# A change to a kernel

A Trainium2 kernel in Tile for eight cores. Each change is traced through the code before it is run; then its result is given, and at the end why.

## The inputs

From the reference program:

~~~python
kernel_name = 'mk_adaln_d1_jaxref_r8_816e53'
~~~

The reference program's inputs, by name, type and shape, before any split over the cores:

~~~text
L0_attn_x: bfloat16 [32, 256, 128]
L0_attn_W_q: bfloat16 [128, 1024]
L0_attn_W_k: bfloat16 [128, 1024]
L0_attn_W_v: bfloat16 [128, 1024]
L0_attn_W_gate: bfloat16 [128, 1024]
L0_attn_b_gate: bfloat16 [1024]
L0_attn_W_o: bfloat16 [1024, 128]
L0_ffn_shared_gate: bfloat16 [256, 128]
L0_ffn_shared_up: bfloat16 [256, 128]
L0_ffn_shared_down: bfloat16 [128, 256]
L0_ffn_gate_w: bfloat16 [8, 128, 256]
L0_ffn_up_w: bfloat16 [8, 128, 256]
L0_ffn_down_w: bfloat16 [8, 256, 128]
L0_ffn_router_w: bfloat16 [8, 128]
L0_ffn_routing_bias: bfloat16 [8]
L0_c: bfloat16 [32, 128]
L0_wmod: bfloat16 [128, 768]
~~~

## The kernel

This version passes the check below.

~~~python
import contextlib
import concourse.bass as bass
from concourse import mybir
BF = mybir.dt.bfloat16
HF = mybir.dt.float16
F32 = mybir.dt.float32
F32R = mybir.dt.float32r
U32 = mybir.dt.uint32
ACT = mybir.ActivationFunctionType
OP = mybir.AluOpType
CORES = ("core_a", "core_b", "hbm")
def input_shard_spec():
    return {"L0_attn_x": (CORES, None, None), "L0_c": (CORES, None)}
def kernel(tc, ins, outs):
    nc = tc.nc
    out = outs[0]
    NB, T, D = 4, 256, 128
    NT = NB * 2
    NTOK = NB * T
    HP = 8
    NE = 9
    with contextlib.ExitStack() as ctx:
        const = ctx.enter_context(tc.sbuf_pool(name="const", bufs=1))
        work = ctx.enter_context(tc.sbuf_pool(name="work", bufs=2))
        order = ctx.enter_context(contextlib.ExitStack())
        order.enter_context(tc.manual_schedule(engines={mybir.EngineType.PE, mybir.EngineType.Activation}))
        early_ctx = ctx.enter_context(contextlib.ExitStack())
        early = early_ctx.enter_context(tc.sbuf_pool(name="early", bufs=1))
        dram = ctx.enter_context(tc.tile_pool(name="dram", bufs=1, space=bass.MemoryType.DRAM))
        c_sb = const.tile([NB, D], BF, name="c_sb")
        nc.scalar.dma_start(out=c_sb[:], in_=ins["L0_c"][:, :])
        x_sb = const.tile([128, NB, 2, D], BF, name="x_sb")
        nc.sync.dma_start(out=x_sb[:], in_=ins["L0_attn_x"].rearrange("b (p n) d -> p b n d", n=2))
        wmod = early.tile([128, 768], BF, name="wmod")
        nc.scalar.dma_start(out=wmod[:], in_=ins["L0_wmod"][:, :])
        def load(name, shape, src, pool=early):
            t = pool.tile(shape, BF, name=name)
            nc.sync.dma_start(out=t[:], in_=src)
            return t
        bgz = early.tile([128, 1024], BF, name="bgz")
        wg = load("wg", [128, 1024], ins["L0_attn_W_gate"][:, :])
        for j in range(4):
            nc.sync.dma_start(out=bgz[32 * j:32 * j + 1, :], in_=ins["L0_attn_b_gate"].rearrange("(o f) -> o f", o=1))
        wv = load("wv", [128, 1024], ins["L0_attn_W_v"][:, :])
        wq = load("wq", [128, 1024], ins["L0_attn_W_q"][:, :])
        wk = load("wk", [128, 1024], ins["L0_attn_W_k"][:, :])
        wo = load("wo", [128, HP, D], ins["L0_attn_W_o"].rearrange("(n p) d -> p n d", p=128), const)
        sg_n = load("sg_n", [128, 2, D], ins["L0_ffn_shared_gate"].rearrange("(n p) h -> p n h", p=128))
        su_n = load("su_n", [128, 2, D], ins["L0_ffn_shared_up"].rearrange("(n p) h -> p n h", p=128))
        sd_n = load("sd_n", [128, 256], ins["L0_ffn_shared_down"][:, :])
        rw_n = load("rw_n", [8, D], ins["L0_ffn_router_w"][:, :])
        rb = const.tile([128, 8], BF, name="rb")
        nc.sync.dma_start(out=rb[:], in_=ins["L0_ffn_routing_bias"].rearrange("(o f) -> o f", o=1).to_broadcast([128, 8]))
        gw = const.tile([128, NE, 256], BF, name="gw")
        nc.sync.dma_start(out=gw[:, 0:8, :], in_=ins["L0_ffn_gate_w"].rearrange("e h i -> h e i"))
        uw = const.tile([128, NE, 256], BF, name="uw")
        nc.sync.dma_start(out=uw[:, 0:8, :], in_=ins["L0_ffn_up_w"].rearrange("e h i -> h e i"))
        dw = const.tile([128, NE, 2, D], BF, name="dw")
        nc.sync.dma_start(out=dw[:, 0:8, :, :], in_=ins["L0_ffn_down_w"].rearrange("e (n p) h -> p e n h", p=128))
        ones_f = const.tile([128, 128], F32, name="ones_f")
        nc.vector.memset(ones_f[:], 1.0)
        mhalf = const.tile([128, 4], F32, name="mhalf")
        nc.vector.memset(mhalf[:], -0.5)
        row1 = const.tile([128, 128], HF, name="row1")
        nc.vector.memset(row1[:], 1.0)
        def tri(t, n, op):
            nc.gpsimd.affine_select(out=t, in_=ones_f[0:n, 0:n], pattern=[[1, n]], compare_op=op, fill=0.0, base=0,
                                    channel_multiplier=-1)
        ident4 = const.tile([NB, NB], F32, name="ident4")
        tri(ident4[:], NB, OP.is_equal)
        ident = const.tile([128, 128], HF, name="ident")
        tri(ident[:], 128, OP.is_equal)
        mask = const.tile([128, 3, 128], HF, name="mask")
        tri(mask[:, 0, :], 128, OP.is_ge)
        tri(mask[:, 1, :], 128, OP.is_ge)
        nc.vector.memset(mask[:, 2, :], 1.0)
        tneg = const.tile([128, 128], HF, name="tneg")
        nc.gpsimd.tensor_scalar(out=tneg[:], in0=mask[:, 0, :], scalar1=1.0, scalar2=None, op0=OP.subtract)
        identb = const.tile([128, 128], BF, name="identb")
        nc.gpsimd.tensor_copy(identb[:], ident[:])
        iota8 = const.tile([128, 8], F32, name="iota8")
        nc.gpsimd.iota(iota8[:], pattern=[[1, 8]], base=0, channel_multiplier=0, allow_small_or_imprecise_dtypes=True)
        def ln(src, n, tag, act_slots):
            st = work.tile([128, n, 6], F32, name=f"st{tag}{n}")
            mv = work.tile([128, n, 2], F32, name=f"mv{tag}{n}")
            for i in range(n):
                nc.vector.bn_stats(out=st[:, i, :], in_=src(i))
            for i in range(n):
                nc.vector.bn_aggr(out=mv[:, i, :], in_=st[:, i, :])
            rstd = work.tile([128, n], F32, name=f"rstd{tag}{n}")
            var = work.tile([128, n], F32, name=f"var{tag}{n}")
            nc.vector.tensor_scalar(out=var[:], in0=mv[:, :, 1], scalar1=1e-5, scalar2=None, op0=OP.add)
            nc.gpsimd.tensor_tensor(out=rstd[:], in0=var[:], in1=mhalf[:, 0:n], op=OP.pow)
            xn = work.tile([128, n, D], HF, name=f"xn{tag}{n}", bufs=1 if (tag, n) == ("b", 4) else 2)
            if act_slots:
                nb = work.tile([128, n], F32, name=f"nb{tag}{n}")
                nc.vector.scalar_tensor_tensor(out=nb[:], in0=mv[:, :, 0], scalar=-1.0, in1=rstd[:], op0=OP.mult, op1=OP.mult)
            for i in range(n):
                if i in act_slots:
                    nc.scalar.activation(xn[:, i, :], src(i), ACT.Identity, scale=rstd[:, i:i + 1], bias=nb[:, i:i + 1])
                else:
                    nc.vector.tensor_scalar(out=xn[:, i, :], in0=src(i), scalar1=mv[:, i, 0:1], scalar2=rstd[:, i:i + 1],
                                            op0=OP.subtract, op1=OP.mult)
            return xn
        hT = early.tile([128, NTOK], HF, name="hT")
        L = early.tile([128, NT, 1024], HF, name="L")
        v = const.tile([128, NT, 1024], HF, name="v")
        qt = const.tile([128, HP, NTOK], F32R, name="qt")
        kt = const.tile([128, HP, NTOK], F32R, name="kt")
        warm = v[:, 0, 0:512]
        nc.vector.memset(warm, 0.0)
        modT = const.tile([128, 6, NB], F32, name="modT")
        ca1 = const.tile([128, NB], F32, name="ca1")
        cb1 = const.tile([128, NB], F32, name="cb1")
        gab = const.tile([128, 2, NB, D], F32, name="gab")
        wog = const.tile([128, NB, HP, D], HF, name="wog")
        rwT = const.tile([128, 8], BF, name="rwT")
        oT01 = const.tile([128, 2, HP, 256], HF, name="oT01")
        oTs = [oT01[:, 0], oT01[:, 1]] + [const.tile([128, HP, 256], HF, name=f"oT{b}")[:] for b in (2, 3)]
        def mask_all(dst, src):
            nc.gpsimd.affine_select(out=dst, in_=src, pattern=[[0, 2], [1, 128]], compare_op=OP.is_ge, fill=0.0,
                                    base=0, channel_multiplier=-1)
        def scores(b, hp, dst):
            t0 = b * 256
            for h in range(2):
                r = slice(h * 64, h * 64 + 64)
                o3 = dst(h).rearrange("p (a f) -> p a f", a=3)
                nc.tensor.matmul(o3[:, 0:3:2, :], lhsT=kt[r, hp, t0:t0 + 128], rhs=qt[r, hp, t0:t0 + 256], start=True, stop=True)
                nc.tensor.matmul(o3[:, 1, :], lhsT=kt[r, hp, t0 + 128:t0 + 256], rhs=qt[r, hp, t0 + 128:t0 + 256],
                                 start=True, stop=True)
        def attend(b, hp, sc, po):
            for h in range(2):
                c0 = hp * 128 + h * 64
                s3 = sc[:, h, :].rearrange("p (a f) -> p a f", a=3)
                nc.tensor.matmul(po[h * 64:h * 64 + 64, :], lhsT=v[:, 2 * b, c0:c0 + 64], rhs=s3[:, 0:3:2, :],
                                 start=True, stop=False)
                nc.tensor.matmul(po[h * 64:h * 64 + 64, 128:256], lhsT=v[:, 2 * b + 1, c0:c0 + 64], rhs=s3[:, 1, :],
                                 start=False, stop=True)
        def masked_scores(b, hp):
            ps = [pA.tile([128, 512], F32, name="ps", tag="A") for h in range(2)]
            scores(b, hp, lambda h: ps[h][:, 0:384])
            sc = work.tile([128, 2, 384], HF, name="sc", bufs=6)
            for h in range(2):
                if h == 0:
                    sf = work.tile([128, 256], F32, name="sf", bufs=3)
                    nc.scalar.copy(sf[:], ps[h][:, 0:256])
                    nc.scalar.copy(sc[:, h, 256:384], ps[h][:, 256:384])
                    mask_all(sc[:, h, 0:256].rearrange("p (a t) -> p a t", a=2), sf[:].rearrange("p (a t) -> p a t", a=2))
                else:
                    nc.vector.tensor_tensor(out=sc[:, h, :], in0=ps[h][:, 0:384], in1=mask4, op=OP.mult)
            return sc
        mask4 = mask[:].rearrange("p a t -> p (a t)")
        pA = ctx.enter_context(tc.psum_pool(name="pA", bufs=6))
        pB = ctx.enter_context(tc.psum_pool(name="pB", bufs=2))
        if True:
            def spin(n):
                for _ in range(n):
                    pw_ = pA.tile([128, 512], F32, name="pw_", tag="A")
                    nc.tensor.matmul(pw_[:], lhsT=warm[:, 0:128], rhs=warm, start=True, stop=True)
            cs = const.tile([NB, D], F32, name="cs")
            nc.scalar.activation(cs[:], c_sb[:], ACT.Silu)
            wmod32 = early.tile([128, 768], F32, name="wmod32")
            nc.gpsimd.tensor_copy(wmod32[:, 0:256], wmod[:, 0:256])
            spin(5)
            pct = pA.tile([128, 512], F32, name="pct", tag="A")
            nc.tensor.transpose(pct[:, 0:NB], cs[:], ident4[:])
            csT = const.tile([128, NB], F32, name="csT")
            nc.scalar.copy(csT[:], pct[:, 0:NB])
            pre = work.tile([1, 1], F32, name="pre")
            nc.scalar.activation(pre[:], csT[0:1, 0:1], ACT.Softplus)
            spin(2)
            def mod_part(js, plus, pname):
                pmod = pA.tile([128, 512], F32, name="pmod", tag="A")
                for j in js:
                    nc.tensor.matmul(pmod[:, j * NB:(j + 1) * NB], lhsT=wmod32[:, j * 128:(j + 1) * 128], rhs=csT[:],
                                     start=True, stop=True)
                nc.scalar.copy(modT[:, js[0], :], pmod[:, js[0] * NB:(js[0] + 1) * NB])
                nc.scalar.activation(plus[:], pmod[:, js[1] * NB:(js[1] + 1) * NB], ACT.Identity, bias=1.0)
            mod_part((0, 1), ca1, "a")
            def zv(bz, bv):
                halves = [slice(n * 512, (n + 1) * 512) for n in range(2)]
                pz = {}
                for j in range(4):
                    t, n = j // 2, j % 2
                    if bz is not None:
                        i = 2 * bz + t
                        pz[j] = pA.tile([128, 512], F32, name="pz", tag="A")
                        nc.tensor.matmul(pz[j][:], lhsT=hT[:, i * 128:(i + 1) * 128], rhs=wg[:, halves[n]], start=True, stop=False)
                    if bv is not None:
                        i = 2 * bv + t
                        pv = pB.tile([128, 512], F32, name="pv", tag="B")
                        nc.tensor.matmul(pv[:], lhsT=hT[:, i * 128:(i + 1) * 128], rhs=wv[:, halves[n]], start=True, stop=True)
                        nc.vector.tensor_copy(v[:, i, halves[n]], pv[:])
                if bz is not None:
                    for j in range(4):
                        r = slice(32 * j, 32 * j + 1)
                        nc.tensor.matmul(pz[j][:], lhsT=row1[r, :], rhs=bgz[r, halves[j % 2]], start=False, stop=True,
                                         tile_position=(32 * j, 0))
                    for j in range(4):
                        nc.scalar.activation(L[:, 2 * bz + j // 2, halves[j % 2]], pz[j][:], ACT.Softplus, scale=-1.0)
            def hts(bp, xn, nspin):
                for j in range(2):
                    b = bp * 2 + j
                    spin(nspin)
                    pt = pA.tile([128, 2, 128], HF, name="pt", tag="A")
                    for i in range(2):
                        nc.tensor.transpose(pt[:, i, :], xn[:, j * 2 + i, :], ident[:])
                    hv = hT[:, b * 256:(b + 1) * 256].rearrange("d (p i) -> d i p", i=2)
                    if j == 0:
                        nc.scalar.activation(hv, pt[:], ACT.Identity, scale=ca1[:, b:b + 1], bias=modT[:, 0, b:b + 1])
                    else:
                        nc.vector.tensor_scalar(out=hv, in0=pt[:], scalar1=ca1[:, b:b + 1], scalar2=modT[:, 0, b:b + 1],
                                                op0=OP.mult, op1=OP.add)
            xns = [ln(lambda i: x_sb[:, bp * 2 + i // 2, i % 2, :], 4, "a", (1, 3)) for bp in range(2)]
            hts(0, xns[0], 3)
            hts(1, xns[1], 1)
            nc.scalar.copy(wmod32[:, 256:768], wmod[:, 256:768])
            zv(0, None)
            order.close()
            order.enter_context(tc.manual_schedule(engines={mybir.EngineType.PE}))
            zv(1, 0)
            pg = pA.tile([128, 512], F32, name="pg", tag="A")
            for gi, j in ((0, 2), (1, 5)):
                nc.tensor.matmul(pg[0:NB, gi * 128:(gi + 1) * 128], lhsT=csT[:], rhs=wmod32[:, j * 128:(j + 1) * 128],
                                 start=True, stop=True)
            hs = early.tile([NB, 256], F32, name="hs")
            nc.vector.tensor_scalar(out=hs[:], in0=pg[0:NB, 0:256], scalar1=0.0, scalar2=0.5, op0=OP.is_ge, op1=OP.subtract)
            mag = early.tile([NB, 256], F32, name="mag")
            nc.vector.tensor_tensor(out=mag[:], in0=pg[0:NB, 0:256], in1=hs[:], op=OP.mult)
            nc.vector.tensor_scalar(out=mag[:], in0=mag[:], scalar1=4.0, scalar2=0.5, op0=OP.mult, op1=OP.max)
            nc.vector.tensor_tensor(out=mag[:], in0=mag[:], in1=hs[:], op=OP.mult)
            gd = dram.tile([2, NB, D], F32, name="gd")
            nc.scalar.dma_start(out=gd[:].rearrange("g b d -> b g d"), in_=mag[:].rearrange("b (g d) -> b g d", g=2))
            nc.sync.dma_start(out=gab[:], in_=gd[:].unsqueeze(0).to_broadcast([128, 2, NB, D]))
            for b in range(NB):
                nc.gpsimd.tensor_tensor(out=wog[:, b], in0=wo[:], in1=gab[:, 0, b, :].unsqueeze(1).to_broadcast([128, HP, D]),
                                        op=OP.mult)
            mod_part((3, 4), cb1, "b")
            zv(2, None)
            zv(3, 1)
            zv(None, 2)
            def decay(hp):
                ch = slice(hp * 128, (hp + 1) * 128)
                es = []
                for n in range(2):
                    pa = pA.tile([128, 4, 128], F32, name="pa", tag="A")
                    for i in range(4):
                        nc.tensor.matmul(pa[:, i, :], lhsT=L[:, n * 4 + i, ch], rhs=(tneg[:] if i % 2 == 0 else mask[:, 0, :]),
                                         start=True, stop=True)
                    eq = early.tile([128, 512], F32, name="eq", bufs=3)
                    ek = early.tile([128, 512], F32, name="ek", bufs=3)
                    nc.scalar.activation(eq[:], pa[:].rearrange("p i t -> p (i t)"), ACT.Exp, scale=-1.0)
                    nc.scalar.activation(ek[:], pa[:].rearrange("p i t -> p (i t)"), ACT.Exp)
                    es.append((eq, ek))
                return es
            def qk(hp, es):
                ch = slice(hp * 128, (hp + 1) * 128)
                for n in range(2):
                    cols = slice(n * 512, (n + 1) * 512)
                    for w_, e_, dst in ((wq, es[n][0], qt), (wk, es[n][1], kt)):
                        pq = pA.tile([128, 512], F32, name="pq", tag="A")
                        nc.tensor.matmul(pq[:], lhsT=w_[:, ch], rhs=hT[:, cols], start=True, stop=True)
                        nc.vector.tensor_tensor(out=dst[:, hp, cols], in0=pq[:], in1=e_[:], op=OP.mult)
            def early_scores(hp):
                return [masked_scores(b, hp) for b in range(2)]
            def early_attend(hp, scs):
                po = pB.tile([128, 2, 256], F32, name="po", tag="B")
                for b in range(2):
                    attend(b, hp, scs[b], po[:, b, :])
                nc.scalar.copy(oT01[:, :, hp, :], po[:])
            SC = {}
            def att_scores(n):
                SC[n] = [masked_scores(2 + n // 4, (n % 4) * 2 + hi) for hi in range(2)]
            def att(n):
                if n < 8:
                    att_scores(n)
                late_attend(2 + (n - 1) // 4, (n - 1) % 4, SC[n - 1])
            def late_attend(b, hq, scs):
                po = pB.tile([128, 2, 256], F32, name="po", tag="B")
                for hi in range(2):
                    attend(b, hq * 2 + hi, scs[hi], po[:, hi, :])
                nc.scalar.copy(oTs[b][:, hq * 2:hq * 2 + 2, :], po[:])
            def shared_weights():
                for src, dst in ((sg_n, gw), (su_n, uw)):
                    pw = pA.tile([128, 1024], BF, name="pw", tag="A")
                    for n in range(2):
                        nc.tensor.transpose(pw[:, n * 128:(n + 1) * 128], src[:, n, :], identb[:])
                    nc.scalar.copy(dst[:, 8, :], pw[:, 0:256])
                pw = pA.tile([128, 1024], BF, name="pw", tag="A")
                for n in range(2):
                    nc.tensor.transpose(pw[:, n * 128:(n + 1) * 128], sd_n[:, n * 128:(n + 1) * 128], identb[:])
                nc.tensor.transpose(pw[:, 256:264], rw_n[:], identb[0:8, 0:8])
                nc.scalar.copy(dw[:, 8, :, :], pw[:, 0:256].rearrange("p (n h) -> p n h", n=2))
                nc.scalar.copy(rwT[:], pw[:, 256:264])
            E = {0: decay(0)}
            zv(None, 3)
            S = {}
            for hp in range(HP):
                if hp + 1 < HP:
                    E[hp + 1] = decay(hp + 1)
                qk(hp, E[hp])
                if hp >= 2:
                    early_attend(hp - 2, S[hp - 2])
                if hp >= 1:
                    S[hp - 1] = early_scores(hp - 1)
                if hp == 0:
                    shared_weights()
                if hp == HP - 1:
                    dummy = work.tile([1, 1], F32, name="dummy")
                    nc.scalar.activation(dummy[:], E[HP - 1][1][1][0:1, 0:1], ACT.Silu)
            S[HP - 1] = early_scores(HP - 1)
            early_attend(HP - 2, S[HP - 2])
            att_scores(0)
            early_attend(HP - 1, S[HP - 1])
        early_ctx.close()
        late = ctx.enter_context(tc.sbuf_pool(name="late", bufs=2, reuse_waits="tile"))
        X2, H2T, H2W, WT, XN = {}, {}, {}, {}, {}
        PY = {}
        def proj(bs, k):
            if k == 0:
                PY[bs] = pA.tile([128, 2 * len(bs), 128], F32, name="py", tag="A")
            py = PY[bs]
            b, i = bs[k // 2], k % 2
            nc.tensor.matmul(py[:, k, :], lhsT=identb[:], rhs=x_sb[:, b, i, :], start=True, stop=False)
            for hp in range(HP):
                nc.tensor.matmul(py[:, k, :], lhsT=oTs[b][:, hp, :].rearrange("c (p i) -> c i p", i=2)[:, i, :],
                                 rhs=wog[:, b, hp, :], start=False, stop=(hp == HP - 1))
        def chain0(bs):
            n = 2 * len(bs)
            x2 = work.tile([128, n, D], F32, name=f"x2_{bs[0]}", bufs=1)
            nc.scalar.copy(x2[:], PY[bs][:])
            for j, b in enumerate(bs):
                X2[b] = x2[:, 2 * j:2 * j + 2, :]
            XN[bs] = ln(lambda i: x2[:, i, :], n, "b", ())
        def chain1(bs):
            n = 2 * len(bs)
            pt = pA.tile([128, n, 128], HF, name="pt2", tag="A")
            for i in range(n):
                nc.tensor.transpose(pt[:, i, :], XN[bs][:, i, :], ident[:])
            h2T = work.tile([128, len(bs), 256], HF, name=f"h2T{bs[0]}", bufs=1)
            for j, b in enumerate(bs):
                nc.scalar.activation(h2T[:, j, :], pt[:, 2 * j:2 * j + 2, :].rearrange("p i t -> p (i t)"), ACT.Identity,
                                     scale=cb1[:, b:b + 1], bias=modT[:, 3, b:b + 1])
                H2T[b] = h2T[:, j, :]
        def chain2(bs):
            n = 2 * len(bs)
            pr = pA.tile([128, n, 8], F32, name="pr", tag="A")
            for k in range(n):
                nc.tensor.matmul(pr[:, k, :], lhsT=H2T[bs[k // 2]][:, (k % 2) * 128:(k % 2 + 1) * 128], rhs=rwT[:],
                                 start=True, stop=True)
            lg = work.tile([128, n, 8], F32, name=f"lg{n}", bufs=4 // n)
            nc.vector.tensor_tensor(out=lg[:], in0=pr[:], in1=rb[:].unsqueeze(1).to_broadcast([128, n, 8]), op=OP.add)
            nc.vector.tensor_scalar(out=lg[:], in0=lg[:], scalar1=1e-30, scalar2=None, op0=OP.add)
            sl = work.tile([128, n, 8], F32, name=f"sl{n}", bufs=4 // n)
            nc.scalar.activation(sl[:], lg[:], ACT.Silu)
            rl = work.tile([128, n, 8], F32, name=f"rl{n}", bufs=4 // n)
            nc.vector.reciprocal(rl[:], lg[:])
            probs = work.tile([128, n, 8], F32, name=f"probs{n}", bufs=4 // n)
            nc.vector.tensor_tensor(out=probs[:], in0=sl[:], in1=rl[:], op=OP.mult)
            top = work.tile([128, n, 8], F32, name=f"top{n}", bufs=4 // n)
            idx = work.tile([128, n, 8], U32, name=f"idx{n}", bufs=4 // n)
            for i in range(n):
                nc.vector.max(out=top[:, i, :], in_=probs[:, i, :])
            for i in range(n):
                nc.vector.max_index(out=idx[:, i, :], in_max=top[:, i, :], in_values=probs[:, i, :])
            ssum = work.tile([128, n], F32, name=f"ssum{n}")
            nc.vector.tensor_tensor(out=ssum[:], in0=top[:, :, 0], in1=top[:, :, 1], op=OP.add)
            rs = work.tile([128, n], F32, name=f"rs{n}")
            nc.vector.reciprocal(rs[:], ssum[:])
            idf = work.tile([128, n, 2], F32, name=f"idf{n}")
            nc.vector.tensor_copy(idf[:], idx[:, :, 0:2])
            s2 = work.tile([128, n, 2], F32, name=f"s2{n}")
            nc.vector.tensor_tensor(out=s2[:], in0=top[:, :, 0:2], in1=rs[:].unsqueeze(2).to_broadcast([128, n, 2]), op=OP.mult)
            wr = work.tile([128, 2 * n, 8], F32, name=f"wr{n}", bufs=4 // n)
            nc.vector.tensor_tensor(out=wr[:], in0=iota8[:].unsqueeze(1).to_broadcast([128, 2 * n, 8]),
                                    in1=idf[:].rearrange("p i j -> p (i j)").unsqueeze(2).to_broadcast([128, 2 * n, 8]), op=OP.is_equal)
            nc.vector.tensor_tensor(out=wr[:], in0=wr[:],
                                    in1=s2[:].rearrange("p i j -> p (i j)").unsqueeze(2).to_broadcast([128, 2 * n, 8]), op=OP.mult)
            wtok = work.tile([128, n, 8], HF, name=f"wtok{bs[0]}", bufs=1)
            w4 = wr[:].rearrange("p (i j) e -> p i j e", j=2)
            nc.vector.tensor_tensor(out=wtok[:], in0=w4[:, :, 0, :], in1=w4[:, :, 1, :], op=OP.add)
            for j, b in enumerate(bs):
                WT[b] = wtok[:, 2 * j:2 * j + 2, :]
        def chain3(b, fast):
            wtok, h2T = WT[b], H2T[b]
            h2w = late.tile([128, 8, 256], HF, name="h2w")
            H2W[b] = h2w
            if not fast:
                pwt = pA.tile([8, 2, 128], HF, name="pwt", tag="A")
                for i in range(2):
                    nc.tensor.transpose(pwt[:, i, :], wtok[:, i, :], ident[:])
                wt = work.tile([8, 256], HF, name="wt")
                nc.scalar.copy(wt[:], pwt[:].rearrange("p i t -> p (i t)"))
                wd = dram.tile([8, 256], HF, name=f"wd{b}")
                nc.sync.dma_start(out=wd[:], in_=wt[:])
                wb = late.tile([128, 8, 256], HF, name="wb")
                nc.sync.dma_start(out=wb[:], in_=wd[:].unsqueeze(0).to_broadcast([128, 8, 256]))
                for eh in range(2):
                    es = slice(eh * 4, eh * 4 + 4)
                    nc.vector.tensor_tensor(out=h2w[:, es, :], in0=wb[:, es, :],
                                            in1=h2T.unsqueeze(1).to_broadcast([128, 4, 256]), op=OP.mult)
            else:
                for eh in range(4):
                    pwb = pA.tile([128, 2, 256], F32, name="pwb", tag="A")
                    for e in range(2):
                        for i in range(2):
                            nc.tensor.matmul(pwb[:, e, i * 128:(i + 1) * 128],
                                             lhsT=wtok[:, i, eh * 2 + e:eh * 2 + e + 1].to_broadcast([128, 128]),
                                             rhs=ident[:], start=True, stop=True)
                    nc.vector.tensor_tensor(out=h2w[:, eh * 2:eh * 2 + 2, :], in0=pwb[:],
                                            in1=h2T.unsqueeze(1).to_broadcast([128, 2, 256]), op=OP.mult)
        PD = {}
        def gateup(b, e, n_):
            h2T = H2T[b]
            usrc = h2T if e == 8 else H2W[b][:, e, :]
            pg = pA.tile([128, 2, 256], F32, name="pg", tag="A")
            for n in range(2):
                nc.tensor.matmul(pg[:, n, :], lhsT=gw[:, e, n * 128:(n + 1) * 128], rhs=h2T, start=True, stop=True)
            sg = late.tile([128, 2, 256], HF, name="sg", bufs=4)
            nc.scalar.activation(sg[:], pg[:], ACT.Silu)
            pu = pA.tile([128, 2, 256], F32, name="pu", tag="A")
            for n in range(2):
                nc.tensor.matmul(pu[:, n, :], lhsT=uw[:, e, n * 128:(n + 1) * 128], rhs=usrc, start=True, stop=True)
            gu = late.tile([128, 2, 256], HF, name="gu", bufs=4)
            if e in (1, 4, 7):
                ub = late.tile([128, 2, 256], HF, name="ub", bufs=2)
                nc.scalar.copy(ub[:], pu[:])
                nc.vector.tensor_tensor(out=gu[:], in0=ub[:], in1=sg[:], op=OP.mult)
            else:
                nc.vector.tensor_tensor(out=gu[:], in0=pu[:], in1=sg[:], op=OP.mult)
            return gu
        def down(b, e, gu, n_):
            if n_ == 0:
                PD[b] = pB.tile([128, 2, 128], F32, name="pd", tag="B")
            pd = PD[b]
            for i in range(2):
                for n in range(2):
                    nc.tensor.matmul(pd[:, i, :], lhsT=gu[:, n, i * 128:(i + 1) * 128], rhs=dw[:, e, n, :],
                                     start=(n_ == 0 and n == 0 and i == 0), stop=(n_ == 8 and n == 1 and i == 1),
                                     skip_group_check=True)
        ov = out.rearrange("(r b) (q n) d -> b q r (n d)", r=8, n=2)
        def finish(b):
            gy2 = work.tile([128, 2, 128], F32, name="gy2", bufs=1)
            nc.vector.tensor_tensor(out=gy2[:], in0=PD[b][:], in1=gab[:, 1, b, :].unsqueeze(1).to_broadcast([128, 2, 128]),
                                    op=OP.mult)
            y = work.tile([128, 2, D], BF, name="y", bufs=NB)
            eng = nc.vector if b == NB - 1 else nc.gpsimd
            eng.tensor_tensor(out=y[:], in0=gy2[:], in1=X2[b], op=OP.add)
            ev = late.tile([128, 8, 2 * D], BF, name="ev", bufs=NB)
            with tc.collective(replica_groups=[list(range(8))], shared_outs=[ev[:]], sems=1) as cc:
                (recv,) = cc.sems
                inc = cc.remote_dma_broadcast_einops(ev[:], y[:].rearrange("p i d -> p (i d)"), remote_sem=recv,
                                                     repeat="R p f -> S p R f")
                cc.wait_inc(recv, inc, acquire=[ev[:]])
            nc.sync.dma_start(out=ov[b], in_=ev[:])
        ORDER = [8, 0, 1, 2, 3, 4, 5, 6, 7]
        def gu_slot(b, n_):
            return lambda: PEND.append((b, ORDER[n_], gateup(b, ORDER[n_], n_), n_))
        PEND, NDOWN = [], {}
        def drain(keep):
            while len(PEND) > keep:
                p = PEND.pop(0)
                down(*p)
                if p[0] in NDOWN:
                    NDOWN[p[0]] += 1
                else:
                    NDOWN[p[0]] = 1
                if NDOWN[p[0]] == 9:
                    finish(p[0])
        A0, A1, A2 = (0,), (1,), (2, 3)
        att(1)
        proj(A0, 0)
        proj(A0, 1)
        chain0(A0)
        att(2)
        proj(A1, 0)
        att(3)
        proj(A1, 1)
        chain0(A1)
        att(4)
        chain1(A0)
        att(5)
        chain2(A0)
        att(6)
        chain1(A1)
        att(7)
        chain2(A1)
        chain3(0, True)
        gu_slot(0, 0)()
        gu_slot(1, 0)()
        att(8)
        proj(A2, 0)
        proj(A2, 1)
        side = {(0, 1): [lambda: proj(A2, 2), lambda: proj(A2, 3), lambda: chain0(A2)], (0, 3): [lambda: chain3(1, False)],
                (0, 8): [lambda: chain1(A2)], (1, 1): [lambda: chain2(A2)],
                (1, 5): [lambda: chain3(2, False)], (1, 6): [lambda: chain3(3, False)]}
        for b in range(NB):
            for n_ in range(9):
                if (b, n_) not in ((0, 0), (1, 0)):
                    gu_slot(b, n_)()
                drain(2)
                if (b, n_) in side:
                    for f in side[b, n_]:
                        f()
        drain(0)
~~~

## The check

Each version is built for the chip and then run in the instruction-level simulator with its race detector on. The run must end, and the outputs must be finite and agree with the reference within bounds. A version can fail by a data race, a semaphore race, a deadlock, NaN or inf, wrong values, a read of memory that it has not written, or a refusal by the build. The simulator fills memory that was never written with NaN and refuses most reads of bytes that still belong to an earlier tile. Tile gives a tile its slot at its first write; tiles of one tag take their slots in the order in which the code first writes them, while other ready work may be reordered; a deadlock over slots is found when the kernel is built.

## Change 1, to the kernel above

~~~diff
--- before.py
+++ after.py
@@ -219,16 +219,20 @@
             order.close()
             order.enter_context(tc.manual_schedule(engines={mybir.EngineType.PE}))
             zv(1, 0)
+            zv(2, 1)
+            zv(3, 2)
             pg = pA.tile([128, 512], F32, name="pg", tag="A")
             for gi, j in ((0, 2), (1, 5)):
                 nc.tensor.matmul(pg[0:NB, gi * 128:(gi + 1) * 128], lhsT=csT[:], rhs=wmod32[:, j * 128:(j + 1) * 128],
                                  start=True, stop=True)
+            gs = early.tile([NB, 256], F32, name="gs")
+            nc.scalar.copy(gs[:], pg[0:NB, 0:256])
             hs = early.tile([NB, 256], F32, name="hs")
-            nc.vector.tensor_scalar(out=hs[:], in0=pg[0:NB, 0:256], scalar1=0.0, scalar2=0.5, op0=OP.is_ge, op1=OP.subtract)
+            nc.gpsimd.tensor_scalar(out=hs[:], in0=gs[:], scalar1=0.0, scalar2=0.5, op0=OP.is_ge, op1=OP.subtract)
             mag = early.tile([NB, 256], F32, name="mag")
-            nc.vector.tensor_tensor(out=mag[:], in0=pg[0:NB, 0:256], in1=hs[:], op=OP.mult)
-            nc.vector.tensor_scalar(out=mag[:], in0=mag[:], scalar1=4.0, scalar2=0.5, op0=OP.mult, op1=OP.max)
-            nc.vector.tensor_tensor(out=mag[:], in0=mag[:], in1=hs[:], op=OP.mult)
+            nc.gpsimd.tensor_tensor(out=mag[:], in0=gs[:], in1=hs[:], op=OP.mult)
+            nc.gpsimd.tensor_scalar(out=mag[:], in0=mag[:], scalar1=4.0, scalar2=0.5, op0=OP.mult, op1=OP.max)
+            nc.gpsimd.tensor_tensor(out=mag[:], in0=mag[:], in1=hs[:], op=OP.mult)
             gd = dram.tile([2, NB, D], F32, name="gd")
             nc.scalar.dma_start(out=gd[:].rearrange("g b d -> b g d"), in_=mag[:].rearrange("b (g d) -> b g d", g=2))
             nc.sync.dma_start(out=gab[:], in_=gd[:].unsqueeze(0).to_broadcast([128, 2, NB, D]))
@@ -236,9 +240,6 @@
                 nc.gpsimd.tensor_tensor(out=wog[:, b], in0=wo[:], in1=gab[:, 0, b, :].unsqueeze(1).to_broadcast([128, HP, D]),
                                         op=OP.mult)
             mod_part((3, 4), cb1, "b")
-            zv(2, None)
-            zv(3, 1)
-            zv(None, 2)
             def decay(hp):
                 ch = slice(hp * 128, (hp + 1) * 128)
                 es = []
@@ -422,7 +423,7 @@
             for n in range(2):
                 nc.tensor.matmul(pu[:, n, :], lhsT=uw[:, e, n * 128:(n + 1) * 128], rhs=usrc, start=True, stop=True)
             gu = late.tile([128, 2, 256], HF, name="gu", bufs=4)
-            if e in (1, 4, 7):
+            if b > 0 and e in (1, 4, 7):
                 ub = late.tile([128, 2, 256], HF, name="ub", bufs=2)
                 nc.scalar.copy(ub[:], pu[:])
                 nc.vector.tensor_tensor(out=gu[:], in0=ub[:], in1=sg[:], op=OP.mult)
@@ -467,39 +468,48 @@
                     NDOWN[p[0]] = 1
                 if NDOWN[p[0]] == 9:
                     finish(p[0])
-        A0, A1, A2 = (0,), (1,), (2, 3)
+        def ffn(b, *ns):
+            for n_ in ns:
+                gu_slot(b, n_)()
+                drain(2)
+        B0, B1, B2, B3 = (0,), (1,), (2,), (3,)
+        def project(bs):
+            proj(bs, 0)
+            proj(bs, 1)
+            chain0(bs)
         att(1)
-        proj(A0, 0)
-        proj(A0, 1)
-        chain0(A0)
+        project(B0)
         att(2)
-        proj(A1, 0)
+        project(B1)
         att(3)
-        proj(A1, 1)
-        chain0(A1)
+        chain1(B0)
         att(4)
-        chain1(A0)
+        chain2(B0)
+        ffn(0, 0)
+        chain1(B1)
+        project(B2)
+        chain2(B1)
         att(5)
-        chain2(A0)
+        chain3(0, True)
+        ffn(0, 1, 2)
         att(6)
-        chain1(A1)
+        chain3(1, False)
+        ffn(0, 3, 4)
+        chain1(B2)
         att(7)
-        chain2(A1)
-        chain3(0, True)
-        gu_slot(0, 0)()
-        gu_slot(1, 0)()
+        ffn(0, 5)
+        chain2(B2)
+        ffn(0, 6)
         att(8)
-        proj(A2, 0)
-        proj(A2, 1)
-        side = {(0, 1): [lambda: proj(A2, 2), lambda: proj(A2, 3), lambda: chain0(A2)], (0, 3): [lambda: chain3(1, False)],
-                (0, 8): [lambda: chain1(A2)], (1, 1): [lambda: chain2(A2)],
-                (1, 5): [lambda: chain3(2, False)], (1, 6): [lambda: chain3(3, False)]}
-        for b in range(NB):
-            for n_ in range(9):
-                if (b, n_) not in ((0, 0), (1, 0)):
-                    gu_slot(b, n_)()
-                drain(2)
-                if (b, n_) in side:
-                    for f in side[b, n_]:
-                        f()
+        project(B3)
+        ffn(0, 7, 8)
+        ffn(1, 0, 1, 2)
+        chain3(2, False)
+        chain1(B3)
+        ffn(1, 3)
+        chain2(B3)
+        ffn(1, 4, 5, 6, 7, 8)
+        chain3(3, False)
+        ffn(2, *range(9))
+        ffn(3, *range(9))
         drain(0)
~~~

### Trace

1. The diff, hunk by hunk.
 - Hunk 1: `zv(2, 1)` and `zv(3, 2)` move ahead of `pg` (pA tag "A", pB tag "B", `L`, `v`). A new `early` tile `gs` [4,256] F32 takes an ACT copy of `pg`. The `hs`/`mag` arithmetic moves from VectorE to GpSimd.
 - Hunk 2: the three later `zv` calls go away.
 - Hunk 3: `gateup` uses the `ub` detour only for `b > 0`.
 - Hunk 4: batches become four singletons, and FFN slots of batch 0 interleave with `att(5)` to `att(8)`. Touched are tags "A", "B", `xnb2`, `lg2` and its neighbours, `x2_*`, `h2T*`, `wtok*`, `h2w`, `wb`, `sg`, `gu`.

2. Do the `zv` calls still cover everything?
 - Gates: `zv(0, None)`, `zv(1, 0)`, `zv(2, 1)`, `zv(3, 2)` write `L` tiles 0 to 7. `decay` reads `L[:, n * 4 + i, ch]` after all four.
 - Values: bv = 0, 1, 2, then the kept `zv(None, 3)`. The first reader of `v`, `early_attend(0, ...)`, comes later at hp = 2.
 - `hT` is complete after `hts(1, ...)`. In one `zv`, four `pz` take four of six "A" slots and are freed by the Softplus activations; each `pv` is freed by its own copy. Coverage is complete.

3. Is the GpSimd arithmetic legal? The Trainium skill's PSUM page says GpSimd cannot access PSUM. The PSUM read is now `nc.scalar.copy(gs[:], pg[0:NB, 0:256])`, and all GpSimd operands (`gs`, `hs`, `mag`) are SBUF. Both matmuls fill columns 0–127 and 128–255 of `pg` on partitions 0–3, exactly the bytes copied. The in-place `mag` steps keep partition and element; all four partitions belong to one Q7 core, and Tile tracks the dependencies. The formula is unchanged: sign half, times 4, floor 0.5, times sign half. No fault here.

4. Does space grow? `early` gains 1,024 bytes per partition. `work` loses the n = 4 "b" tags, among them `xnb4` 1,024, `stb4` 192, six 128-byte router tags 768, `wr4` 256. `x2_2` falls from 2,048 to 1,024 and `x2_3` adds 1,024; `h2T` and `wtok` split likewise. The n = 2 tags already existed with the same bufs. The net falls.

5. Is every attention output ready before its projection? `att(n)` performs `late_attend(2 + (n - 1) // 4, (n - 1) % 4, ...)`. `att(1)` to `att(4)` finish batch 2, and `project(B2)` follows `att(4)`. `att(5)` to `att(8)` finish batch 3, and `project(B3)` follows `att(8)`. Batches 0 and 1 were finished by `early_attend(7)`. Closed by that order.

6. Are the dictionaries filled before use?
 - Batch 0: `chain1(B0)`, `chain2(B0)`, then `ffn(0, 0)`, where ORDER[0] = 8 reads `H2T[0]` only. `chain3(0, True)` precedes `ffn(0, 1, 2)`.
 - Batch 1: project after `att(2)`, chain1 after `ffn(0, 0)`, then chain2, chain3 after `att(6)`, all before `ffn(1, 0, 1, 2)`.
 - Batch 2: chain1 after `att(6)`, chain2 after `ffn(0, 5)`, chain3 before `ffn(2, ...)`.
 - Batch 3: chain1, chain2 and chain3 all precede `ffn(3, ...)`.
 - Slots 0 to 8 occur once for each batch, so `NDOWN` reaches 9 and `finish` runs four times.

7. Can `xnb2`, with two slots, block? B0 takes slot 0 and B1 slot 1. `project(B2)` needs slot 0, read by `chain1(B0)`, already earlier on PE. `project(B3)` needs slot 1, whose reader `chain1(B1)` is also earlier. Router tags with two slots are read inside `chain2` itself, while the lasting `x2_b`, `h2Tb` and `wtokb` have names of their own.

8. Does `h2w`, with two slots, block? Batches 0 and 1 fill both. `chain3(2, False)` comes after `ffn(0, 7, 8)`, where the last reader `gateup(0, 7)` has been issued. `chain3(3, False)` follows the last `gateup` of batch 1. No PE instruction between depends on the new tile. `wb` is read within its own chain3.

9. Can "B" deadlock, now that `pd` overlaps `po`? In `ffn(0, 1, 2)` the third entry makes `drain(2)` run `down(0, 8, ...)`, opening PD[0]. It stays live through `att(6)`, `att(7)` and `att(8)`, each needing a `po`. Two slots: PD[0] holds one, and each `po` uses the other, freed by `nc.scalar.copy(oTs[b]...)`, which depends only on that `po`. Slots come from a free pool, so a `po` does not wait for PD[0]'s slot. PD[1] opens after the final `down` of batch 0, with no `po` left. This closes.

10. Does the open accumulation in `pd` get corrupted? The Trainium skill says a `first_mm` clears only the bank it writes. PD[0] and `po` are different live tiles, hence different banks, and no `py`, `pg` or `ps` shares them. Within `pd` the sole start is at n_ = 0, n = 0, i = 0, as the two i columns require: i = 1 finds clear bits and overwrites.

11. `gu`, four slots: PEND is at most 3 before a drain, with one `gu` per entry, so a slot remains. `sg` is consumed by its `gu`. For b = 0, `in0=pu[:], in1=sg[:]` has one PSUM input, within VectorE's limit. Tag "A" in `gateup`: each tile's readers wait on work earlier on PE.

12. Late memory laid over early: `sg` and `gu` are now first written during `ffn(0, 0)`. Early tiles' last readers (`qk`, `decay`, `dummy`) precede on PE or feed earlier PE work, and `reuse_waits="tile"` adds the waits. `finish(0)` and its collective fall in `ffn(1, 0, 1, 2)`, after all GpSimd masks, so its receive wait cannot hold up attention.

13. Weighing: no place led to a fault. The riskiest new access is PD[0] staying live in "B" beside three more `po` tiles; the copy of each `po` and the free-pool slot close it. The forecast is that the version should pass.

Verdict before the run: it passes the check (chance of passing: 86 in 100).

### Result

The version passed the check.

## Why change 1 passed

A near version deadlocked:

~~~text
concourse.bass_interp.DeadlockException: Deadlock detected!
Tile po_1426 (needed by I-1427, InstMatmult from kernel.py::135) is waiting for a slot of tag 'B' of pool 'pB' (bufs=2); all of that tag's slots are held by pd_1382, pd_1397.
If the tiles on a line above must be live at the same time, raise bufs= for their tag or give some of them another tag.
Core 0, ins I-1428, InstMatmult from kernel.py::137 deadlocked waiting for instruction I-1427, InstMatmult from kernel.py::135 to start in instruction I-1428
Core 0, ins I-1429, InstMatmult from kernel.py::135 deadlocked waiting for instruction I-1427, InstMatmult from kernel.py::135 to start in instruction I-1429
[cut]
~~~

From that version to this one:

~~~diff
--- before.py
+++ after.py
@@ -489,5 +489,4 @@
         chain1(B1)
         project(B2)
-        ffn(1, 0)
         chain2(B1)
         att(5)
@@ -505,5 +504,5 @@
         project(B3)
         ffn(0, 7, 8)
-        ffn(1, 1, 2)
+        ffn(1, 0, 1, 2)
         chain3(2, False)
         chain1(B3)
~~~

The schedule could most easily have broken on PSUM tag "B": `pB` has `bufs=2`, and both `po` and `pd` use it. Code rule: a `pd` keeps its slot from the first `down` of its batch until `finish` has read it, while each `po` needs a slot until its `nc.scalar.copy`.

`drain(2)` pops PEND in order. Here `ffn(0, 0)` queues one entry, `ffn(0, 1, 2)` makes three, and the pop opens PD[0]. PD[0] holds one slot through `att(6)`, `att(7)` and `att(8)`, and their `po` tiles use the other in turn. The line that keeps it right is `ffn(1, 0, 1, 2)`, placed after `att(8)`: batch 1's first entry is popped only after batch 0's ninth, with no `po` left.

The near version had `ffn(1, 0)` before `chain2(B1)`. PEND then began with batch 0 slot 0 and batch 1 slot 0, so the two pops in `ffn(0, 1, 2)` opened PD[0] and PD[1]. The message says so: `po_1426` waits for tag 'B', held by `pd_1382, pd_1397`. That `po` is likely the one of `att(6)`, the next to follow. Neither `pd` can finish first, since PE keeps program order under `manual_schedule`.

The kernel before the change queued both first slots early too, but drained none until after `att(8)`.

The trace in hindsight. The forecast was right. Step 9 decided it: one `pd` beside one `po` at a time, with PD[1] opened after the last `down` of batch 0.

Step 2, "The first reader of `v`, `early_attend(0, ...)`": false, since `spin` reads `v[:, 0, 0:512]` as `warm` long before; `early_attend` is the first reader of the computed values.

Step 12, "precede on PE or feed earlier PE work": false for `dummy`, a ScalarE activation whose output nothing reads; `reuse_waits="tile"` covers it.

Step 12, "so its receive wait cannot hold up attention": by default `cc.wait_inc` itself executes nothing and holds no engine.

The pass settles for the checker the slot doubts of steps 7, 8, 9 and 11. Step 11's line on tag "A" was asserted, not traced. The chip was not run.

To carry over. When FFN slots are interleaved with attention in this kernel, replay PEND through `drain(2)` and count the open `pd` tiles at every later `po`: with `bufs=2` on tag "B", only one may be open.
